# A change to a kernel

A Trainium2 kernel in raw Bass. Each change is traced through the code before it is run; then its result is given, and at the end why.

## The inputs

From the reference program:

~~~python
kernel_name = 'mk_decoder_postln_d2_seqx_r8_d1acb9'
~~~

The reference program's inputs, by name, type and shape:

~~~text
x: float32 [16, 128, 256]
ctx_2048: float32 [16, 128, 256]
L0_attn_W_in: float32 [256, 1156]
L0_attn_conv_w: float32 [640, 4]
L0_attn_conv_b: float32 [640]
L0_attn_dt_bias: float32 [4]
L0_attn_A_log: float32 [4]
L0_attn_D: float32 [4]
L0_attn_norm_w: float32 [512]
L0_attn_W_out: float32 [512, 256]
L0_xattn_Wq: float32 [512, 256]
L0_xattn_Wk: float32 [256, 64]
L0_xattn_Wv: float32 [256, 64]
L0_xattn_Wsk: float32 [256, 64]
L0_xattn_Wsv: float32 [256, 64]
L0_xattn_Wo: float32 [256, 256]
L0_ffn_weight: float8_e4m3fn [256, 256]
L0_ffn_weight_scale: float32 []
L0_ffn_input_scale: bfloat16 []
L1_attn_W_Q: float32 [16, 128, 256]
L1_attn_W_K: float32 [16, 128, 256]
L1_attn_W_V: float32 [16, 128, 256]
L1_attn_W_O: float32 [16, 256, 128]
L1_xattn_time_decay: float32 [256]
L1_xattn_time_first: float32 [256]
L1_ffn_w1: float32 [1024, 256]
L1_ffn_g1: float32 [256]
L1_ffn_w2: float32 [1024, 256]
L1_ffn_g2: float32 [256]
L1_ffn_w3: float32 [256, 1024]
L1_ffn_g3: float32 [1024]
~~~

## The kernel

This version passes the check below. Parts that the changes do not touch are left out, as marked.

~~~python
from contextlib import ExitStack
import concourse.bass as bass
from concourse import mybir
F32 = mybir.dt.float32
BF16 = mybir.dt.bfloat16
I32 = mybir.dt.int32
U8 = mybir.dt.uint8
FP8 = mybir.dt.float8e4
ACT = mybir.ActivationFunctionType
ALU = mybir.AluOpType
AX_X = mybir.AxisListType.X
B, T, D = 16, 128, 256
# ... lines 13 to 18 left out
AH, AE = 16, 128
FF = 1024
KF = FF // 128
MASKED = -1e30
ROUND = 1.5 * 2.0 ** 23
ATANH_HALF = 0.5493061443340549
LN_EPS, SSM_EPS, RMS_EPS = 1e-5, 1e-5, 1e-8
class Step:
    def __init__(self, t, parity, peeled):
        self.t, self.parity, self.peeled = t, parity, peeled
    def due(self, lag):
        if self.peeled:
            return [(self.t - lag, (self.t - lag) % 2)] if 0 <= self.t - lag < B else []
        return [(self.t - lag, (self.parity - lag) % 2)]
def pipeline(eng, step, depth):
# ... lines 34 to 36 left out
    with eng.Fori(head // 2, B // 2) as pair:
# ... lines 38 to 40 left out
    for t in range(B, B + depth):
        step(Step(t, t % 2, True))
def need(eng, sem, value):
    if isinstance(value, int) and value <= 0:
        return
    eng.wait_ge(sem, value)
def decoder(nc, a):
# ... lines 48 to 53 left out
    with ctx:
# ... lines 55 to 59 left out
        x_res = sb("x_res", [128, B, D])
# ... lines 61 to 91 left out
        wkvd = sb("wkvd", [128, KD, 2])
        dec = sb("dec", [128, KD])
        eu = sb("eu", [128, KD])
        g12 = sb("g12", [128, 2, D])
        g3 = sb("g3", [128, FF])
        wt1 = sb("wt1", [128, KD, FF], BF16)
        wt2 = sb("wt2", [128, KD, FF], BF16)
        wt3 = sb("wt3", [128, KF, D], BF16)
        tern = sb("tern", [128, 3, 8])
        cf = sb("cf", [128, 3])
        big = sb("big", [128, 4 * AH * AE * KD])
        wqk_a = big[:, 0:2 * KD * AH * AE].rearrange("p (w k n) -> p w k n", w=2, k=KD)
        wv_a = big[:, 2 * KD * AH * AE:3 * KD * AH * AE].rearrange("p (k n) -> p k n", k=KD)
        wo_a = big[:, 3 * KD * AH * AE:].rearrange("p (h n) -> p h n", h=AH)
        raw = [big[:, n * 2048:(n + 1) * 2048] for n in range(3)]
        tmp_lt = big[:, 3 * 2048:4 * 2048]
        w8t = tmp_lt[:, 0:KD * D]
        w8m = tmp_lt[:, KD * D:KD * D + KD * D // 4].bitcast(U8)
        work = sb("work", [128, 13312])
        room = [0]
        def take(shape, dt=F32):
# ... lines 113 to 118 left out
            assert room[0] <= 13312, room[0]
# ... lines 120 to 134 left out
        s_big = sem("s_big")
        s_out = sem("s_out")
        PREP_STEPS = 21
        ln_names = ["mamba", "cross", "fp8", "causal", "wkv", "ffn"]
        ln_sum = {n: sem(f"ln_sum_{n}") for n in ln_names}
        ln_rstd = {n: sem(f"ln_rstd_{n}") for n in ln_names}
        ln_done = {n: sem(f"ln_done_{n}") for n in ln_names}
# ... lines 142 to 149 left out
        def ln_power(pool, ph, i, p, kept=2):
            need(pool, ln_sum[ph], 3 * i + 3)
            need(pool, ln_done[ph], i + 1 - kept)
            settle(pool)
            nc.gpsimd.tensor_scalar(rstd[:, p, 0:1], mv[:, p, 1:2], LN_EPS, 1.0, ALU.add, ALU.mult)\
# ... lines 155 to 158 left out
        def ln_apply(dve, ph, i, p):
            need(dve, ln_rstd[ph], 2 * i + 2)
            nc.vector.tensor_scalar(x_res[:, i, :] if isinstance(i, int) else x_res[:, bass.ds(i, 1), :],
                                    res[:, p, :] if isinstance(i, int) else res[:, p:p + 1, :],
                                    mv[:, p, 0:1], rstd[:, p, 1:2],
                                    ALU.subtract, ALU.mult).then_inc(ln_done[ph], 1)
# ... lines 165 to 175 left out
        dts = take([4, B, NH])
        dt = take([B, NH])
        a_dt = take([B, NH])
# ... lines 179 to 188 left out
        xT_all = big[:, 8192:8192 + B * D].rearrange("p (i k t) -> p i k t", i=B, k=KD)
# ... lines 190 to 211 left out
        def mamba_sync(sp):
            def step(st):
# ... lines 214 to 217 left out
                if st.peeled and st.t == 1:
# ... lines 219 to 223 left out
        def mamba_tensor(pe):
            def step(st):
# ... lines 226 to 231 left out
                for i, p in st.due(2):
                    if st.peeled and st.t == 2:
# ... lines 234 to 240 left out
                    need(pe, ln_sum["mamba"], 3 * i - 5)
# ... lines 242 to 260 left out
                if st.peeled and st.t == 1:
                    need(pe, m_all, 16)
                    for s in range(B):
# ... lines 264 to 268 left out
                for i, p in st.due(3):
                    if st.peeled and st.t == 3:
                        need(pe, s_wout, 4)
                    need(pe, m_yte, i + 1)
                    need(pe, ln_sum["mamba"], 3 * i - 2)
                    need(pe, m_mix, 5 * i + 6 if not isinstance(i, int) else min(5 * i + 6, 5 * B))
# ... lines 275 to 288 left out
        def mamba_scalar(act):
            def step(st):
# ... lines 291 to 314 left out
                if st.peeled and st.t == 1:
                    r = bank[5][:, 0:B * NH].rearrange("p (i h) -> p i h", i=B)
# ... lines 317 to 333 left out
        def mamba_gpsimd(pool):
            def step(st):
                if st.peeled and st.t == 1:
                    need(pool, m_sp, 4)
                    nc.gpsimd.tensor_tensor(dt, dts[:, 1, :, :], dts[:, 3, :, :], ALU.add).then_inc(m_dt, 1)
                    need(pool, m_dt, 1)
                    nc.gpsimd.tensor_tensor(a_dt, dt, neg_a[:, :].unsqueeze(1).to_broadcast([128, B, NH]), ALU.mult).then_inc(m_dt, 1)
# ... lines 341 to 347 left out
                for i, p in st.due(2):
                    need(pool, m_sq, i + 1)
                    need(pool, ln_sum["mamba"], 3 * i - 5)
                    settle(pool)
                    nc.gpsimd.tensor_scalar(ms[:, p, 1:2], ms[:, p, 0:1], 1.0 / DI, SSM_EPS, ALU.mult, ALU.add).then_inc(m_rs, 1)
                    need(pool, m_rs, 2 * i + 1)
                    nc.gpsimd.tensor_tensor(ms[:, p, 2:3], ms[:, p, 1:2], half[:, 0:1], ALU.pow).then_inc(m_rs, 1)
                for i, p in st.due(3):
                    ln_power(pool, "mamba", i, p)
            pipeline(pool, step, 3)
        def mamba_vector(dve):
            def step(st):
# ... lines 360 to 371 left out
                for i, p in st.due(1):
                    need(dve, m_ev, 9 * i + 7)
                    for k in range(3):
                        for c in range(NCH):
                            if k > 0:
                                need(dve, m_conv, 15 * i + NCH * (k - 1) + c + 1)
                            nc.vector.scalar_tensor_tensor(cv[:, p, c, :], pad[:, p, c, 1 + k:1 + k + T], conv_w[:, c, k:k + 1],
                                                           cv[:, p, c, :], ALU.mult, ALU.add).then_inc(m_conv, 1)
                    need(dve, m_ev, 9 * i + 9)
                    need(dve, m_yg, i - 1)
                    nc.vector.scalar_tensor_tensor(zg[:, p, :], ez[:, p, :], 1.0, zc[:, p, :], ALU.add, ALU.mult).then_inc(m_zg, 1)
                for i, p in st.due(3):
                    need(dve, m_o, i + 1)
                    need(dve, m_rs, 2 * i + 2)
                    need(dve, ln_done["mamba"], i - 1)
                    nc.vector.scalar_tensor_tensor(res[:, p:p + 1, :], bank[6][:, 256:512].unsqueeze(1), ms[:, p, 2:3], row(x_res, i),
                                                   ALU.mult, ALU.add).then_inc(ln_sum["mamba"], 1)
                    ln_stats(dve, "mamba", i, p)
# ... lines 390 to 395 left out
                for i, p in st.due(1):
                    need(dve, m_th, i + 1)
                    need(dve, m_c, 3 * i - 3)
                    nc.vector.scalar_tensor_tensor(bcT[0:64, p, 0, :], ev[0:64, p, 4, :], 1.0, cv[0:64, p, 4, :], ALU.add, ALU.mult)\
                        .then_inc(m_silu, 1)
                    nc.vector.scalar_tensor_tensor(bcT[0:64, p, 1, :], ev[64:128, p, 4, :], 1.0, cv[64:128, p, 4, :], ALU.add, ALU.mult)\
                        .then_inc(m_silu, 1)
                    nc.vector.scalar_tensor_tensor(u[:, p, :, :], ev[:, p, 0:4, :], 1.0, cv[:, p, 0:4, :], ALU.add, ALU.mult)\
                        .then_inc(m_silu, 1)
                for i, p in st.due(4):
                    ln_apply(dve, "mamba", i, p)
                if st.peeled and st.t == 2:
# ... lines 408 to 459 left out
        def cross_sync(sp):
            sp.wait_ge(ln_done["mamba"], B)
# ... lines 462 to 469 left out
        def cross_tensor(pe):
            pe.wait_ge(ln_done["mamba"], B)
# ... lines 472 to 484 left out
            def scores_t(live, unit):
                s, c, j = unit // 4, unit // 2 % 2, 2 * (unit % 2)
                for i, p in live:
                    need(pe, c_ex, 16 * i + 2 * unit - 2)
                    if unit == 1:
                        need(pe, c_kte, upto(2 * i + 4, 2 * B))
# ... lines 491 to 501 left out
            def weighted_values(live, s):
                for i, p in live:
                    need(pe, c_ex, 16 * i + 8 * s + 8)
                    need(pe, c_ve, upto(i + 2, B))
# ... lines 506 to 511 left out
            def outputs_transposed(live, s):
                for i, p in live:
                    if s == 0:
                        need(pe, c_pve, 2 * i + 2)
                        need(pe, c_mte, upto(2 * i + 3, 2 * B))
# ... lines 517 to 522 left out
            def step(st):
                new, first, second, third = st.due(0), st.due(1), st.due(2), st.due(3)
# ... lines 525 to 552 left out
                for i, p in new:
# ... lines 554 to 563 left out
                for i, p in new:
# ... lines 565 to 575 left out
                outputs_transposed(third, 1)
                scores_t(second, 4)
                scores(first, 4)
                for i, p in first:
                    need(pe, c_pe, upto(2 * i + 4, 2 * B))
                    for s in range(2):
                        for k in range(KD):
                            last = nc.tensor.matmul(bank[6][:, 64 * s:64 * s + 64], xcT[:, p, 2 * s + k, :], wkv_x[:, s, k, 64:128],
                                                    start=k == 0, stop=k == 1)
                    last.then_inc(c_v, 1)
                scores_t(second, 5)
                scores(first, 5)
                weighted_values(second, 0)
                for i, p in third:
                    need(pe, c_on, 4 * i + 4)
                    for k in range(KD):
                        last = nc.tensor.transpose(bank[7][:, k * T:(k + 1) * T], on[:, k * 128:(k + 1) * 128], ident[:, :])
                    last.then_inc(c_nt, 1)
                scores_t(second, 6)
                scores(first, 6)
                for i, p in third:
                    need(pe, c_nte, i + 1)
                    for k in range(KD):
                        last = nc.tensor.matmul(bank[7][:, 0:D], onT[:, k, :], wo_x[:, k, :], start=k == 0, stop=k == 1)
                    last.then_inc(c_wo, 1)
# ... lines 601 to 606 stand in the diff
            def weights(live, unit):
                s, c, j = unit // 4, unit // 2 % 2, 2 * (unit % 2)
                for i, p in live:
                    if unit % 4 == 0:
                        need(act, c_pv, 2 * i - 1 + s)
                    need(act, c_st, 8 * i + unit + 1)
                    for b in range(2):
                        nc.scalar.activation(pT[s][:, c, :, j + b, :], bank[2 + j + b][:, :].rearrange("p (g t) -> p g t", g=4), ACT.Exp)\
# ... lines 615 to 624 stand in the diff
                        need(act, c_mt, 2 * i + n + 1)
                        nc.scalar.copy(qmT[:, 8 * n:8 * n + 8, :], bankb[7 - n].rearrange("p (h t) -> p h t", h=8)).then_inc(c_mte, 1)
                weights(second, 0)
                for i, p in new:
                    need(act, c_xt, i + 1)
                    need(act, c_v, i - 1)
                    nc.scalar.copy(xcT[:, p, KD:2 * KD, :], bank[6][:, 0:D].rearrange("p (k t) -> p k t", k=KD)).then_inc(c_xte, 1)
                weights(second, 1)
                weights(second, 2)
                for i, p in new:
                    need(act, c_pj, i + 1)
                    need(act, c_sp, 10 * i)
                    nc.scalar.activation(q_f, bank[6][:, 0:D], ACT.Copy, scale=float(XD) ** -0.5).then_inc(c_pe, 1)
                    nc.scalar.copy(k_f, bank[6][:, D:D + 128].rearrange("p (s g d) -> p s g d", s=2, g=XG)).then_inc(c_pe, 1)
                weights(second, 3)
                weights(second, 4)
                for i, p in first:
                    need(act, c_v, i + 1)
                    need(act, c_pv, 2 * i - 2)
                    nc.scalar.copy(v_tok[:, p, :, :, 0:XD], bank[6][:, 0:128].rearrange("p (s g d) -> p s g d", s=2, g=XG)).then_inc(c_ve, 1)
                weights(second, 5)
                weights(second, 6)
                for i, p in third:
                    need(act, c_nt, i + 1)
# ... lines 649 to 654 stand in the diff
            def step(st):
                for i, p in st.due(0):
                    need(pool, c_xt, i - 1)
                    need(pool, ln_done["mamba"], i + 1)
                    settle(pool)
                    nc.gpsimd.tensor_copy(xs_c[:, p:p + 1, :], row(x_res, i)).then_inc(c_xs, 1)
                    q_h = q_f.rearrange("p (h d) -> p h d", d=XD)
                    q_rh = q_r.rearrange("p (h d) -> p h d", d=XD)
                    need(pool, c_pe, 2 * i + 1)
                    need(pool, c_mt, 2 * i - 2)
                    settle(pool)
                    nc.gpsimd.tensor_copy(q_tok[:, p, :, 0:3 * XD].rearrange("p h (n d) -> p h n d", d=XD),
                                          q_h.unsqueeze(2).to_broadcast([128, XH, 3, XD])).then_inc(c_sp, 1)
                    need(pool, c_sp, 10 * i + 1)
                    settle(pool)
                    nc.gpsimd.tensor_tensor(q_rh, q_h, q_tok[:, p, :, 0:XD], ALU.subtract).then_inc(c_sp, 1)
                    need(pool, c_sp, 10 * i + 2)
                    settle(pool)
                    nc.gpsimd.tensor_copy(q_tok[:, p, :, 3 * XD:5 * XD].rearrange("p h (n d) -> p h n d", d=XD),
                                          q_rh.unsqueeze(2).to_broadcast([128, XH, 2, XD])).then_inc(c_sp, 1)
                    need(pool, c_sp, 10 * i + 3)
                    settle(pool)
                    nc.gpsimd.tensor_tensor(q_tok[:, p, :, 5 * XD:6 * XD], q_rh, q_tok[:, p, :, 3 * XD:4 * XD], ALU.subtract).then_inc(c_sp, 1)
                    k_h = k_f.rearrange("p s g d -> p (s g) d")
                    k_rh = k_r.rearrange("p s g d -> p (s g) d")
                    k_t = k_tok[:, :, :, 0, :].rearrange("p s g n -> p (s g) n")
                    k_u = k_tok[:, :, :, 1, :].rearrange("p s g n -> p (s g) n")
                    need(pool, c_pe, 2 * i + 2)
                    need(pool, c_kt, 2 * i)
                    settle(pool)
                    nc.gpsimd.tensor_copy(k_t[:, :, 0:XD], k_h).then_inc(c_sp, 1)
                    nc.gpsimd.tensor_copy(k_t[:, :, 3 * XD:7 * XD].rearrange("p g (n d) -> p g n d", d=2 * XD)[:, :, :, 0:XD],
                                          k_h.unsqueeze(2).to_broadcast([128, 2 * XG, 2, XD])).then_inc(c_sp, 1)
                    need(pool, c_sp, 10 * i + 6)
                    settle(pool)
                    nc.gpsimd.tensor_tensor(k_rh, k_h, k_t[:, :, 0:XD], ALU.subtract).then_inc(c_sp, 1)
                    need(pool, c_sp, 10 * i + 7)
                    settle(pool)
                    nc.gpsimd.tensor_copy(k_t[:, :, XD:7 * XD].rearrange("p g (n d) -> p g n d", d=3 * XD)[:, :, :, 0:XD],
                                          k_rh.unsqueeze(2).to_broadcast([128, 2 * XG, 2, XD])).then_inc(c_sp, 1)
                    need(pool, c_sp, 10 * i + 8)
                    settle(pool)
                    nc.gpsimd.tensor_tensor(k_t[:, :, 2 * XD:3 * XD], k_rh, k_t[:, :, XD:2 * XD], ALU.subtract).then_inc(c_sp, 1)
                    need(pool, c_sp, 10 * i + 9)
                    settle(pool)
                    nc.gpsimd.tensor_copy(k_u[:, :, 0:6 * XD], k_t[:, :, 0:6 * XD]).then_inc(c_sp, 1)
# ... lines 701 to 706 stand in the diff
                n, j = unit // 2, 2 * (unit % 2)
                for i, p in live:
                    need(dve, c_s, 8 * i + unit + 1)
                    for b in range(2):
                        nc.vector.tensor_reduce(mx[:, p, 2 * n:2 * n + 2, j + b], bank[b][:, :].rearrange("p (g k) -> p g k", g=2),
                                                AX_X, ALU.max).then_inc(c_mx, 1)
            def own_terms(live, s):
                half_h = slice(16 * s, 16 * s + 16)
                for i, p in live:
                    need(dve, c_mx, 16 * i + 8 * s + 8)
                    need(dve, c_qt, 2 * i + 2)
                    mx_h = mx[:, p, 4 * s:4 * s + 4, :].rearrange("p g j -> p (g j)")
                    part = [q_tok[:, p, half_h, OWN_TERM + n] for n in range(3)]
                    nc.vector.tensor_tensor(own[:, 0, half_h], neg_pos[:, half_h], mx_h, ALU.subtract).then_inc(c_qmm, 1)
                    nc.vector.tensor_tensor(part[0], neg_pos[:, half_h], mx_h, ALU.subtract).then_inc(c_qmm, 1)
                    need(dve, c_qmm, 10 * i + 5 * s + 2)
                    nc.vector.tensor_tensor(own[:, 1, half_h], own[:, 0, half_h], part[0], ALU.subtract).then_inc(c_qmm, 1)
                    nc.vector.tensor_tensor(part[1], own[:, 0, half_h], part[0], ALU.subtract).then_inc(c_qmm, 1)
                    need(dve, c_qmm, 10 * i + 5 * s + 4)
                    nc.vector.tensor_tensor(part[2], own[:, 1, half_h], part[1], ALU.subtract).then_inc(c_qmm, 1)
            def over_sums(live, s):
                for i, p in live:
                    o = bank[7][:, :].rearrange("p (j g d) -> p j g d", j=XR, d=32)
                    need(dve, c_ot, 2 * i + s + 1)
                    need(dve, c_nt, i)
                    nc.vector.reciprocal(rc[:, s, :, :].unsqueeze(3), o[:, :, :, XD:XD + 1]).then_inc(c_on, 1)
# ... lines 733 to 741 left out
            def step(st):
# ... lines 743 to 748 left out
                    need(dve, c_s, 8 * i)
                    for n in range(2):
                        need(dve, c_qt, 2 * i + n + 1)
                        nc.vector.tensor_copy(qT[:, 8 * n:8 * n + 8, :], bankb[n].rearrange("p (h t) -> p h t", h=8)).then_inc(c_qte, 1)
                for i, p in second:
                    need(dve, c_mt, 2 * i + 2)
                    nc.vector.tensor_copy(q_tok[:, p, :, OWN_TERM:QR], own_pos[:, :, :]).then_inc(c_own, 1)
                maxima(first, 0)
                for i, p in st.due(4):
                    ln_apply(dve, "cross", i, p)
                maxima(first, 1)
                over_sums(third, 0)
                maxima(first, 2)
                maxima(first, 3)
                own_terms(first, 0)
                over_sums(third, 1)
                maxima(first, 4)
                maxima(first, 5)
                values_out(second, 0)
                maxima(first, 6)
                for i, p in third:
                    need(dve, c_wo, i + 1)
                    need(dve, ln_done["cross"], i - 1)
                    nc.vector.tensor_tensor(res[:, p:p + 1, :], bank[7][:, 0:D].unsqueeze(1), row(x_res, i), ALU.add)\
                        .then_inc(ln_sum["cross"], 1)
                    ln_stats(dve, "cross", i, p)
# ... lines 775 to 780 stand in the diff
        f_e = take([D])
        f_s = take([D])
        f_q = take([D], BF16)
        f_qT = take([KD, T], BF16)
        GR, GW = 4, 4 * AE
        a_x = take([2, D])
        a_xT = take([2, KD, T])
        a_q = take([AH, T])
        a_k = take([AH, T])
        a_v = take([AH, AE])
        a_p = take([2, 4, T])
        a_pT = take([2, 4, T])
        a_z = take([AH, T])
        a_m = take([2, 4])
        a_sum = take([2, 4])
        a_r = take([2, 4])
        SEG = T + 1
        w_x = take([1, D])
        w_yT = take([KD, T])
        free_in = w_in[:, :, :].rearrange("p a b -> p (a b)")
        free_out = w_out[:, :, :].rearrange("p a b -> p (a b)")
        W4 = 2 * KD * SEG
        w_in4 = free_in[:, 0:W4].rearrange("p (a k s) -> p a k s", a=2, k=KD)
        w_sum = free_in[:, W4:2 * W4].rearrange("p (a k s) -> p a k s", a=2, k=KD)
        w_dec = free_in[:, 2 * W4:3 * W4].rearrange("p (a k s) -> p a k s", a=2, k=KD)
# ... lines 806 to 843 left out
        def middle_tensor(pe):
            pe.wait_ge(ln_done["cross"], B)
            bank7b = bank[7][:, :].bitcast(BF16)
            def step(st):
                lin, proj, attn, wkv = st.due(0), st.due(1), st.due(2), st.due(3)
                if st.peeled and st.t == 1:
                    pe.wait_ge(s_big, 64)
# ... lines 851 to 857 left out
                for n in range(GR + 3):
# ... lines 859 to 867 left out
                    for i, p in proj if n < GR else []:
# ... lines 869 to 872 left out
                        for w in range(2):
                            for j in range(4):
                                h = 4 * n + j
                                for k in range(KD):
                                    last = nc.tensor.matmul(bank[1 + w][:, j * T:(j + 1) * T], wqk_a[:, w, k, h * AE:(h + 1) * AE],
# ... lines 878 to 894 left out
                    for i, p in proj if 2 <= n <= GR + 1 else []:
                        need(pe, a_ve, 4 * i + n - 2)
                        for k in range(KD):
                            last = nc.tensor.matmul(bank[3][:, :], a_xT[:, p, k, :], wv_a[:, k, (n - 2) * GW:(n - 1) * GW],
# ... lines 899 to 920 left out
                    for i, p in wkv if n == 3 else []:
                        need(pe, w_xs, i + 1)
                        need(pe, ln_sum["fp8"], upto(3 * i + 10, 3 * B))
                        need(pe, a_xte, upto(i + 3, B))
# ... lines 925 to 934 left out
        def middle_scalar(act):
            act.wait_ge(ln_done["cross"], B)
            bank7b = bank[7][:, :].bitcast(BF16)
            def step(st):
                lin, proj, attn, wkv = st.due(0), st.due(1), st.due(2), st.due(3)
                if st.peeled and st.t == 2:
# ... lines 941 to 975 left out
        def middle_gpsimd(pool):
            pool.wait_ge(ln_done["cross"], B)
            nc.gpsimd.memset(w_in4.rearrange("p a k s -> p (a k) s")[:, :, 0:1], 0.0).then_inc(w_set, 1)
            nc.gpsimd.memset(w_dec.rearrange("p a k s -> p (a k) s")[:, :, 0:1], 0.0).then_inc(w_set, 1)
            def step(st):
# ... lines 981 to 983 left out
                for n in range(GR):
# ... lines 985 to 988 left out
                    for i, p in wkv if n == 1 else []:
                        need(pool, w_xt, i)
                        need(pool, ln_done["causal"], i + 1)
# ... lines 992 to 995 left out
                for i, p in lin:
                    need(pool, a_xt, i - 1)
                    need(pool, ln_done["fp8"], i + 1)
# ... lines 999 to 1003 left out
        def middle_vector(dve):
            dve.wait_ge(ln_done["cross"], B)
# ... lines 1006 to 1009 left out
            def quantise(i):
# ... lines 1011 to 1020 left out
                nc.vector.tensor_tensor(f_s, f_c[:, 0, :], f_e, ALU.add).then_inc(f_quant, 1)
                need(dve, f_quant, 6 * i + 5)
                nc.vector.tensor_tensor(f_q, f_s, f_e, ALU.subtract).then_inc(f_quant, 1)
            def recurrence(i, p):
# ... lines 1025 to 1029 left out
                nc.vector.tensor_tensor_scan(w_sum.rearrange("p a b c -> p (a b c)"), w_dec.rearrange("p a b c -> p (a b c)"),
                                             w_in4.rearrange("p a b c -> p (a b c)"), 0.0, ALU.mult, ALU.add).then_inc(w_kv, 1)
                need(dve, w_kv, 6 * i + 2)
                for k in range(KD):
                    nc.vector.scalar_tensor_tensor(w_nd[:, :, k, :], w_in4[:, :, k, 1:SEG], eu[:, k:k + 1], w_sum[:, :, k, 0:T],
                                                   ALU.mult, ALU.add).then_inc(w_kv, 1)
                need(dve, w_kv, 6 * i + 4)
                nc.vector.reciprocal(w_nd[:, 1, :, :], w_nd[:, 1, :, :]).then_inc(w_kv, 1)
# ... lines 1038 to 1040 left out
            def step(st):
                lin, proj, attn, wkv = st.due(0), st.due(1), st.due(2), st.due(3)
                for i, p in wkv:
                    need(dve, a_o, i + 1)
                    need(dve, ln_done["causal"], i)
                    nc.vector.tensor_tensor(res[:, LNC:LNC + 1, :], bank[6][:, 0:D].unsqueeze(1), row(x_res, i), ALU.add)\
                        .then_inc(ln_sum["causal"], 1)
                    ln_stats(dve, "causal", i, LNC, 1)
                for n in range(GR + 1):
# ... lines 1050 to 1058 left out
                    for i, p in attn if n < GR else []:
                        need(dve, a_ex, 16 * i + 4 * n + 4)
                        need(dve, a_nm, 4 * i + n - 1)
                        nc.vector.reciprocal(a_r[:, n % 2, :], a_sum[:, n % 2, :]).then_inc(a_rc, 1)
# ... lines 1063 to 1072 left out
                    for i, p in lin if n == 2 else []:
                        need(dve, f_o, i + 1)
                        need(dve, ln_done["fp8"], i)
                        nc.vector.scalar_tensor_tensor(res[:, LN8:LN8 + 1, :], bank[7][:, 0:D].unsqueeze(1), s_x[:, 2:3], row(x_res, i),
                                                       ALU.mult, ALU.add).then_inc(ln_sum["fp8"], 1)
# ... lines 1078 to 1080 left out
                for i, p in wkv:
                    recurrence(i, p)
                    need(dve, w_yt, i + 1)
                    need(dve, ln_done["wkv"], i)
                    nc.vector.tensor_tensor(res[:, LNW:LNW + 1, :], bank[7][:, 0:D].unsqueeze(1), row(x_res, i), ALU.add)\
# ... lines 1086 to 1090 left out
        MSX, RSX, AM1, AM2, RC1, RC2, F1, F2, HF1, HF2, MSH, RSH, AMH, AH_, RCH, FH = range(16)
# ... lines 1092 to 1099 left out
        g_hg = take([2, FF])
# ... lines 1101 to 1107 left out
        g_t = sem("g_t")
# ... lines 1109 to 1113 left out
        g_rh = sem("g_rh")
        g_g3 = sem("g_g3")
        g_am = sem("g_am")
        g_fh = sem("g_fh")
        g_hz = sem("g_hz")
# ... lines 1119 to 1122 left out
        def ffn_sync(sp):
            sp.wait_ge(ln_done["wkv"], B)
            def step(st):
                for i, p in st.due(0):
                    need(sp, ln_done["ffn"], i + 1)
                    sp.dma_start(row(a["out"], i), row(x_res, i)).then_inc(s_out, 16)
            pipeline(sp, step, 0)
            sp.wait_ge(s_out, 16 * B)
        def ffn_tensor(pe):
            pe.wait_ge(ln_done["wkv"], B)
            bank0, bank5 = bank[0][:, :].bitcast(BF16), bank[5][:, :].bitcast(BF16)
            def step(st):
                for i, p in st.due(1):
# ... lines 1136 to 1139 left out
                    last.then_inc(g_t, 1)
# ... lines 1141 to 1146 left out
                for i, p in st.due(1):
# ... lines 1148 to 1150 left out
                    for w, wt in enumerate((wt1, wt2)):
                        for n in range(2):
                            for k in range(KD):
                                last = nc.tensor.matmul(bank[1 + 2 * w + n][:, :], g_qT[:, p, 2 * w + k, :], wt[:, k, n * 512:(n + 1) * 512],
                                                        start=k == 0, stop=k == 1)
                    last.then_inc(g_up, 1)
                for i, p in st.due(4):
                    need(pe, g_the, i + 1)
                    need(pe, ln_sum["ffn"], 3 * i - 2)
                    for k in range(KF):
                        last = nc.tensor.matmul(bank[6][:, 0:D], g_hqT[:, k, :], wt3[:, k, :], start=k == 0, stop=k == KF - 1)
                    last.then_inc(g_dn, 1)
            pipeline(pe, step, 4)
        def ffn_scalar(act):
            act.wait_ge(ln_done["wkv"], B)
            bank0, bank5 = bank[0][:, :].bitcast(BF16), bank[5][:, :].bitcast(BF16)
            def step(st):
# ... lines 1168 to 1180 left out
                for i, p in st.due(1):
                    need(act, g_t, i + 1)
# ... lines 1183 to 1188 left out
                for i, p in st.due(3):
                    need(act, g_hz, i + 1)
                    need(act, g_th, i - 1)
                    nc.scalar.activation(g_hq[:, p, :], g_hg[:, p, :], ACT.Identity, bias=less_round[:, 0:1]).then_inc(g_hi, 1)
                for i, p in st.due(2):
                    need(act, g_hh, 3 * i + 3)
                    need(act, g_fh, 4 * i - 4)
                    need(act, g_mh, i)
                    nc.scalar.activation(g_junk, g_h[:, p, :], ACT.Square, accum_out=g_sc[:, p, MSH:MSH + 1]).then_inc(g_mh, 1)
            pipeline(act, step, 4)
        def ffn_gpsimd(pool):
            pool.wait_ge(ln_done["wkv"], B)
            def step(st):
                for i, p in st.due(0):
                    need(pool, g_ms, i + 1)
                    settle(pool)
                    nc.gpsimd.tensor_scalar(g_sc[:, p, RSX:RSX + 1], g_sc[:, p, MSX:MSX + 1], 1.0 / D, RMS_EPS, ALU.mult, ALU.add).then_inc(g_rs, 1)
                    need(pool, g_rs, 2 * i + 1)
                    nc.gpsimd.tensor_tensor(g_sc[:, p, MSX:MSX + 1], g_sc[:, p, RSX:RSX + 1], half[:, 0:1], ALU.pow).then_inc(g_rs, 1)
                for i, p in st.due(2):
                    need(pool, g_hh, 3 * i + 3)
                    need(pool, g_hi, i - 1)
                    nc.gpsimd.tensor_tensor(g_hg[:, p, :], g_h[:, p, :], g3[:, :], ALU.mult).then_inc(g_g3, 1)
                    need(pool, g_mh, i + 1)
                    settle(pool)
                    nc.gpsimd.tensor_scalar(g_sc[:, p, RSH:RSH + 1], g_sc[:, p, MSH:MSH + 1], 1.0 / FF, RMS_EPS, ALU.mult, ALU.add).then_inc(g_rh, 1)
                    need(pool, g_rh, 2 * i + 1)
                    nc.gpsimd.tensor_tensor(g_sc[:, p, MSH:MSH + 1], g_sc[:, p, RSH:RSH + 1], half[:, 0:1], ALU.pow).then_inc(g_rh, 1)
                for i, p in st.due(4):
                    ln_power(pool, "ffn", i, p)
            pipeline(pool, step, 4)
        def ffn_vector(dve):
            dve.wait_ge(ln_done["wkv"], B)
            def col(p, n, m=1):
                return g_sc[:, p, n:n + m]
            def step(st):
                for i, p in st.due(2):
                    need(dve, g_ex, 4 * i + 4)
                    need(dve, g_mh, i - 1)
                    need(dve, g_g3, i - 1)
                    for n in range(2):
                        nc.vector.scalar_tensor_tensor(g_h[:, p, n * 512:(n + 1) * 512], bank[1 + n][:, :], col(p, F1),
# ... lines 1231 to 1269 stand in the diff
                for i, p in st.due(4):
                    need(dve, g_dn, i + 1)
                    need(dve, g_fh, 4 * i + 4)
                    need(dve, ln_done["ffn"], i - 1)
                    nc.vector.scalar_tensor_tensor(res[:, p:p + 1, :], bank[6][:, 0:D].unsqueeze(1), col(p, FH), row(x_res, i),
                                                   ALU.mult, ALU.add).then_inc(ln_sum["ffn"], 1)
                    ln_stats(dve, "ffn", i, p)
                for i, p in st.due(5):
                    ln_apply(dve, "ffn", i, p)
            pipeline(dve, step, 5)
        MAMBA_LOADS, MAMBA_READY = 10, 10
        LATER_LOADS = 25
        s_neg = sem("s_neg")
        s_tern = sem("s_tern")
        s_tot = sem("s_tot")
        s_log = sem("s_log")
        s_dec = sem("s_dec")
        s_clamp = sem("s_clamp")
        def prepare_mamba_vector(dve):
            dve.wait_ge(s_const, 16 * MAMBA_LOADS)
            dve.wait_ge(s_neg, 1)
            nc.vector.tensor_scalar(neg_a[:, :], neg_a[:, :], -1.0, None, ALU.mult).then_inc(s_ready, 1)
            nc.vector.tensor_scalar(conv_w[:, :, :], conv_w[:, :, :], 0.5, None, ALU.mult).then_inc(s_ready, 1)
            nc.vector.tensor_scalar(conv_b[:, :], conv_b[:, :], 0.5, None, ALU.mult).then_inc(s_ready, 1)
            for h in range(NH):
                nc.vector.tensor_scalar(d_eye[:, h, :], ident[:, :], d_row[:, h:h + 1], None, ALU.mult).then_inc(s_ready, 1)
        def prepare_vector(dve):
            dve.wait_ge(s_later, 16 * LATER_LOADS)
            steps = [0]
            def link(ins):
                steps[0] += 1
                ins.then_inc(s_tern, 1)
                dve.wait_ge(s_tern, steps[0])
            for m in range(3):
                link(nc.vector.tensor_reduce(tern[:, m, 0:1], raw[m], AX_X, ALU.add, apply_absolute_value=True))
            assert steps[0] == 3
            nc.vector.tensor_scalar(eu[:, :], wkvd[:, :, 1], 60.0, -60.0, ALU.min, ALU.max).then_inc(s_clamp, 1)
            bits = w8[:, :, :].rearrange("p a b -> p (a b)").bitcast(U8)
            link(nc.vector.tensor_scalar(w8m[:, :], bits, 0x7F, None, ALU.bitwise_and))
            link(nc.vector.tensor_scalar(w8t[:, :], w8m[:, :], 120.0, None, ALU.is_ge))
            link(nc.vector.scalar_tensor_tensor(w8m[:, :], w8t[:, :], -8.0, bits, ALU.mult, ALU.add))
            link(nc.vector.scalar_tensor_tensor(w8b[:, :, :].rearrange("p a b -> p (a b)"), w8t[:, :], 1.0, w8m[:, :].bitcast(FP8),
                                                ALU.add, ALU.mult))
            link(nc.vector.tensor_copy(s_x[:, 0:1], s_xb[:, :]))
            link(nc.vector.reciprocal(s_x[:, 1:2], s_x[:, 0:1]))
            link(nc.vector.tensor_tensor(s_x[:, 2:3], s_x[:, 0:1], s_w[:, :], ALU.mult))
            dve.wait_ge(s_tot, 1)
            link(nc.vector.tensor_scalar(tern[:, :, 1], bank[7][:, 0:3], 1.0 / (D * FF), None, ALU.mult))
            link(nc.vector.tensor_scalar(tern[:, :, 2], tern[:, :, 1], 1e-8, ATANH_HALF, ALU.add, ALU.mult))
            link(nc.vector.tensor_scalar(tern[:, :, 3], tern[:, :, 2], -1.0, None, ALU.mult))
# ... lines 1320 to 1333 stand in the diff
        def prepare_scalar(act):
            act.wait_ge(s_later, 16 * LATER_LOADS)
            nc.scalar.activation(dec[:, :], wkvd[:, :, 0], ACT.Exp).then_inc(s_dec, 1)
            act.wait_ge(s_clamp, 1)
            nc.scalar.activation(eu[:, :], eu[:, :], ACT.Exp).then_inc(s_dec, 1)
            act.wait_ge(s_dec, 2)
            nc.scalar.activation(dec[:, :], dec[:, :], ACT.Exp, scale=-1.0).then_inc(s_dec, 1)
            act.wait_ge(s_tern, 11)
            nc.scalar.activation(tern[:, :, 4], tern[:, :, 1], ACT.Ln, bias=1.0).then_inc(s_log, 1)
            nc.scalar.activation(tern[:, :, 5], tern[:, :, 1], ACT.Ln, bias=1.0, scale=-1.0).then_inc(s_log, 1)
        @block.sync
        def _(sp):
            for dst, src in ((w_in, "W_in"), (ident, "ident"), (le, "le"), (gt, "gt"), (ones, "ones"),
                             (conv_w, "conv_w"), (conv_b, "conv_b"), (dt_bias, "dt_bias")):
                sp.dma_start(dst[tuple(slice(None) for _ in dst.shape)], a[src]).then_inc(s_const, 16)
            sp.dma_start(neg_a[:, :], a["A_log"].to_broadcast([128, NH])).then_inc(s_const, 16)
            sp.dma_start(d_row[:, :], a["D"].to_broadcast([128, NH])).then_inc(s_const, 16)
            mamba_sync(sp)
            cross_sync(sp)
            sp.wait_ge(ln_done["cross"], B)
            sp.dma_start(wo_a, a["WO"]).then_inc(s_big, 16)
            middle_sync(sp)
            ffn_sync(sp)
        @block.gpsimd
        def _(pool):
            nc.gpsimd.memset(half[:, :], -0.5).then_inc(s_ready, 1)
            nc.gpsimd.memset(less_round[:, :], -ROUND).then_inc(s_ready, 1)
            nc.gpsimd.memset(pad[:, :, :, 0:4].rearrange("p a b c -> p (a b) c"), 0.0).then_inc(s_ready, 1)
            for dst, src in ((identb, "identb"), (mask_q, "mask_q"), (mask_k, "mask_k"), (mask_c, "mask_c"), (wq_x, "x_Wq"),
                             (wkv_x, "x_Wkv"), (wo_x, "x_Wo"), (w8, "W8"), (wkvd, "wkvd")):
                pool.dma_start(dst[tuple(slice(None) for _ in dst.shape)], a[src]).then_inc(s_later, 16)
            for dst, src in ((q_tok[:, 0, :, :], "q_init"), (q_tok[:, 1, :, :], "q_init"), (k_tok[:, :, :, :, :], "k_init"),
                             (own_pos[:, :, :], "own_pos"), (v_init[:, 0, :, :, :], "v_init"), (v_init[:, 1, :, :, :], "v_init"),
                             (neg_pos[:, :], "neg_pos"), (raw[0], "w1"), (raw[1], "w2"), (raw[2], "w3")):
                pool.dma_start(dst, a[src]).then_inc(s_later, 16)
            for dst, src in ((s_w[:, :], "ws"), (s_xb[:, :], "is"), (g12[:, 0, :], "g1"), (g12[:, 1, :], "g2"), (g3[:, :], "g3")):
                pool.dma_start(dst, a[src].to_broadcast(list(dst.shape))).then_inc(s_later, 16)
            pool.dma_start(s_x[:, 0:1], a["ws"].to_broadcast([128, 1])).then_inc(s_later, 16)
            pool.wait_ge(s_ready, MAMBA_READY)
            pool.wait_ge(s_const, 16 * MAMBA_LOADS)
            mamba_gpsimd(pool)
            pool.wait_ge(s_later, 16 * LATER_LOADS)
            cross_gpsimd(pool)
            middle_gpsimd(pool)
            ffn_gpsimd(pool)
        @block.scalar
        def _(act):
            act.wait_ge(s_const, 16 * MAMBA_LOADS)
            nc.scalar.activation(neg_a[:, :], neg_a[:, :], ACT.Exp).then_inc(s_neg, 1)
            act.wait_ge(s_ready, MAMBA_READY)
            mamba_scalar(act)
            prepare_scalar(act)
            cross_scalar(act)
            middle_scalar(act)
            ffn_scalar(act)
        @block.tensor
        def _(pe):
            pe.wait_ge(s_const, 16 * MAMBA_LOADS)
# ... lines 1392 to 1398 stand in the diff
        @block.vector
        def _(dve):
            prepare_mamba_vector(dve)
            dve.wait_ge(s_ready, MAMBA_READY)
            mamba_vector(dve)
            prepare_vector(dve)
            cross_vector(dve)
            middle_vector(dve)
            ffn_vector(dve)
def constants(np, bf16):
    n = np.arange(128)
    eye = np.eye(128, dtype=np.float32)
    delta = n[:, None] - n[None, :]
    near = [np.where((delta >= 0) & (delta < w), 0.0, MASKED).astype(np.float32) for w in (64, 32)]
    causal = np.where(delta >= 0, 0.0, MASKED).astype(np.float32)
    slope = (2.0 ** (-8.0 * np.arange(XH) / XH)).astype(np.float32)
    slope_pos = slope[None, :] * n[:, None].astype(np.float32)
    def parts(m):
        one = m.astype(bf16)
        two = (m - one.astype(np.float32)).astype(bf16)
        return np.stack([one, two, (m - one.astype(np.float32) - two.astype(np.float32)).astype(bf16)], -1)
    own = parts(-slope_pos)
    q = np.zeros((128, XH, 64), bf16)
    q[:, :, 6 * XD:6 * XD + 3] = parts(slope)
    q[:, :, 6 * XD + 3:6 * XD + 6] = own
# ... lines 1424 to 1436 left out
def kernel(**inputs):
# ... lines 1438 to 1446 left out
    def channel_major(x):
        return x.reshape(B, T, KD, 128).transpose(3, 0, 2, 1).reshape(128, B, KD * T)
    kv = [np.concatenate([chunks(w["L0_xattn_" + k]), chunks(w["L0_xattn_" + v])], -1) for k, v in (("Wsk", "Wsv"), ("Wk", "Wv"))]
    arrays = {
# ... lines 1451 to 1457 left out
        "WQ": chunks(w["L1_attn_W_Q"].reshape(AH * AE, D).T), "WK": chunks(w["L1_attn_W_K"].reshape(AH * AE, D).T),
        "WV": chunks(w["L1_attn_W_V"].reshape(AH * AE, D).T), "WO": w["L1_attn_W_O"].transpose(2, 0, 1),
        "wkvd": np.stack([w["L1_xattn_time_decay"].reshape(KD, 128).T, w["L1_xattn_time_first"].reshape(KD, 128).T], -1),
# ... lines 1461 to 1468 left out
    aps["out"] = nc.dram_tensor("out", (128, B, D), F32, kind="ExternalOutput").ap()
# ... lines 1470 to 1472 left out
~~~

## The check

Each version is built for the chip and then run in the instruction-level simulator with its race detector on. The run must end, and the outputs must be finite and agree with the reference within bounds. A version can fail by a data race, a semaphore race, a deadlock, NaN or inf, wrong values, a read of memory that it has not written, or a refusal by the build. The simulator fills memory that was never written with NaN and refuses most reads of bytes that still belong to an earlier tile.

## Change 1, to the kernel above

~~~diff
--- before.py
+++ after.py
@@ -601,6 +601,8 @@
                 scores_t(second, 7)
                 scores(first, 7)
                 weighted_values(second, 1)
+                if st.peeled and st.t == 0:
+                    prepare_tensor(pe)
             pipeline(pe, step, 3)
         def cross_scalar(act):
             act.wait_ge(ln_done["mamba"], B)
@@ -615,10 +617,6 @@
                             .then_inc(c_ex, 1)
             def step(st):
                 new, first, second, third = st.due(0), st.due(1), st.due(2), st.due(3)
-                if st.peeled and st.t in (1, 2, 3):
-                    act.wait_ge(s_tern, PREP_STEPS)
-                    dst, src = ((wqk_a[:, 0, :, :], "WQ"), (wqk_a[:, 1, :, :], "WK"), (wv_a, "WV"))[st.t - 1]
-                    act.dma_start(dst, a[src]).then_inc(s_big, 16)
                 for i, p in second:
                     need(act, c_st, 8 * i)
                     for n in range(2):
@@ -649,6 +647,10 @@
                     need(act, c_wo, i)
                     nc.scalar.copy(onT.rearrange("p a b -> p (a b)"), bank[7][:, 0:D]).then_inc(c_nte, 1)
                 weights(second, 7)
+                if st.peeled and 3 <= st.t <= 5:
+                    act.wait_ge(s_tern, PREP_STEPS)
+                    dst, src = ((wqk_a[:, 0, :, :], "WQ"), (wqk_a[:, 1, :, :], "WK"), (wv_a, "WV"))[st.t - 3]
+                    act.dma_start(dst, a[src]).then_inc(s_big, 16)
             pipeline(act, step, 3)
         def cross_gpsimd(pool):
             pool.wait_ge(ln_done["mamba"], B)
@@ -701,6 +703,12 @@
                 for i, p in st.due(3):
                     ln_power(pool, "cross", i, p)
             pipeline(pool, step, 3)
+        def ternary_weights(dve, m):
+            need(dve, s_tern, PREP_STEPS - 6 + 2 * m)
+            nc.vector.tensor_scalar(tmp_lt, raw[m], tern[:, m, 3:4], None, ALU.is_lt).then_inc(s_tern, 1)
+            need(dve, s_tern, PREP_STEPS - 6 + 2 * m + 1)
+            nc.vector.scalar_tensor_tensor((wt1, wt2, wt3)[m][:, :, :].rearrange("p a b -> p (a b)"), raw[m], tern[:, m, 2:3], tmp_lt,
+                                           ALU.is_gt, ALU.subtract).then_inc(s_tern, 1)
         def cross_vector(dve):
             dve.wait_ge(ln_done["mamba"], B)
             def maxima(live, unit):
@@ -775,6 +783,8 @@
                 maxima(first, 7)
                 own_terms(first, 1)
                 values_out(second, 1)
+                if st.peeled and st.t < 3:
+                    ternary_weights(dve, st.t)
             pipeline(dve, step, 4)
         room[0] = 0
         f_c = take([1, D])
@@ -1231,39 +1241,48 @@
                                                        g_h2[:, p, n * 512:(n + 1) * 512], ALU.mult, ALU.mult).then_inc(g_hh, 1)
                     need(dve, g_hh, 3 * i + 2)
                     nc.vector.scalar_tensor_tensor(g_h[:, p, :], g_e[:, p, :], 1.0, g_h[:, p, :], ALU.add, ALU.mult).then_inc(g_hh, 1)
-                for i, p in st.due(3):
+                old, new = st.due(3), st.due(0)
+                for i, p in old:
                     need(dve, g_g3, i + 1)
                     nc.vector.tensor_reduce(col(p, AMH), g_hg[:, p, :], AX_X, ALU.max, apply_absolute_value=True).then_inc(g_am, 1)
-                    need(dve, g_am, i + 1)
-                    need(dve, g_rh, 2 * i + 2)
-                    nc.vector.tensor_scalar(col(p, AH_), col(p, AMH), col(p, MSH), 1e-4, ALU.mult, ALU.max).then_inc(g_fh, 1)
-                    need(dve, g_fh, 4 * i + 1)
-                    nc.vector.reciprocal(col(p, RCH), col(p, AH_)).then_inc(g_fh, 1)
-                    need(dve, g_fh, 4 * i + 2)
-                    nc.vector.tensor_scalar(col(p, RCH), col(p, RCH), col(p, MSH), 127.0, ALU.mult, ALU.mult).then_inc(g_fh, 1)
-                    nc.vector.tensor_scalar(col(p, FH), col(p, AH_), cf[:, 2:3], 1.0 / 127.0, ALU.mult, ALU.mult).then_inc(g_fh, 1)
-                    need(dve, g_fh, 4 * i + 3)
-                    nc.vector.tensor_scalar(g_hg[:, p, :], g_hg[:, p, :], col(p, RCH), ROUND, ALU.mult, ALU.add).then_inc(g_hz, 1)
-                for i, p in st.due(0):
+                for i, p in new:
                     need(dve, g_rs, 2 * i + 2)
                     need(dve, g_qz, 4 * i)
                     for w in range(2):
                         nc.vector.scalar_tensor_tensor(g_x[:, w:w + 1, :], row(x_res, i), col(p, MSX), g12[:, w:w + 1, :],
                                                        ALU.mult, ALU.mult).then_inc(g_gx, 1)
+                for i, p in old:
+                    need(dve, g_am, i + 1)
+                    need(dve, g_rh, 2 * i + 2)
+                    nc.vector.tensor_scalar(col(p, AH_), col(p, AMH), col(p, MSH), 1e-4, ALU.mult, ALU.max).then_inc(g_fh, 1)
+                for i, p in new:
                     need(dve, g_gx, 5 * i + 2)
                     nc.vector.tensor_reduce(col(p, AM1, 2), g_x, AX_X, ALU.max, apply_absolute_value=True).then_inc(g_gx, 1)
+                for i, p in old:
+                    need(dve, g_fh, 4 * i + 1)
+                    nc.vector.reciprocal(col(p, RCH), col(p, AH_)).then_inc(g_fh, 1)
+                for i, p in new:
                     need(dve, g_gx, 5 * i + 3)
                     nc.vector.tensor_scalar(col(p, AM1, 2), col(p, AM1, 2), 1e-4, 1.0 / 127.0, ALU.max, ALU.mult).then_inc(g_gx, 1)
+                for i, p in old:
+                    need(dve, g_fh, 4 * i + 2)
+                    nc.vector.tensor_scalar(col(p, RCH), col(p, RCH), col(p, MSH), 127.0, ALU.mult, ALU.mult).then_inc(g_fh, 1)
+                    nc.vector.tensor_scalar(col(p, FH), col(p, AH_), cf[:, 2:3], 1.0 / 127.0, ALU.mult, ALU.mult).then_inc(g_fh, 1)
+                for i, p in new:
                     need(dve, g_gx, 5 * i + 4)
                     need(dve, g_hh, 3 * i - 4)
                     nc.vector.reciprocal(col(p, RC1, 2), col(p, AM1, 2)).then_inc(g_gx, 1)
                     nc.vector.tensor_tensor(col(p, F1, 2), col(p, AM1, 2), cf[:, 0:2], ALU.mult).then_inc(g_f, 1)
+                for i, p in old:
+                    need(dve, g_fh, 4 * i + 3)
+                    nc.vector.tensor_scalar(g_hg[:, p, :], g_hg[:, p, :], col(p, RCH), ROUND, ALU.mult, ALU.add).then_inc(g_hz, 1)
+                for i, p in new:
                     need(dve, g_f, 2 * i + 1)
                     nc.vector.tensor_scalar(col(p, HF1, 2), col(p, F1, 2), 0.5, None, ALU.mult).then_inc(g_f, 1)
                     need(dve, g_gx, 5 * i + 5)
-                    need(dve, g_t, i - 1)
                     for w in range(2):
                         nc.vector.tensor_scalar(g_x[:, w, :], g_x[:, w, :], col(p, RC1 + w), ROUND, ALU.mult, ALU.add).then_inc(g_qz, 1)
+                    need(dve, g_t, i - 1)
                     for w in range(2):
                         need(dve, g_qz, 4 * i + 1 + w)
                         nc.vector.tensor_scalar(g_q[:, p, w, :], g_x[:, w, :], ROUND, None, ALU.subtract).then_inc(g_qz, 1)
@@ -1320,14 +1339,9 @@
             dve.wait_ge(s_log, 2)
             link(nc.vector.tensor_tensor(cf[:, :], tern[:, :, 4], tern[:, :, 5], ALU.subtract))
             link(nc.vector.tensor_scalar(cf[:, :], cf[:, :], 0.5, None, ALU.mult))
-            for m, wt in enumerate((wt1, wt2, wt3)):
-                link(nc.vector.tensor_scalar(tmp_lt, raw[m], tern[:, m, 3:4], None, ALU.is_lt))
-                link(nc.vector.scalar_tensor_tensor(wt[:, :, :].rearrange("p a b -> p (a b)"), raw[m], tern[:, m, 2:3], tmp_lt,
-                                                    ALU.is_gt, ALU.subtract))
-            assert steps[0] == PREP_STEPS
+            assert steps[0] == PREP_STEPS - 6
         def prepare_tensor(pe):
             pe.wait_ge(s_tern, 3)
-            pe.wait_ge(ln_done["mamba"], B)
             for m in range(3):
                 last = nc.tensor.matmul(bank[7][:, m:m + 1], ones[:, :], tern[:, m, 0:1], start=True, stop=True)
             last.then_inc(s_tot, 1)
@@ -1392,7 +1406,6 @@
             pe.wait_ge(s_ready, MAMBA_READY)
             mamba_tensor(pe)
             pe.wait_ge(s_later, 16 * LATER_LOADS)
-            prepare_tensor(pe)
             cross_tensor(pe)
             middle_tensor(pe)
             ffn_tensor(pe)
~~~

### Trace

1. The hunks, in order.
   - `cross_tensor` step: adds `if st.peeled and st.t == 0: prepare_tensor(pe)` after `weighted_values(second, 1)`. It touches bank 7, `tern`, `s_tern`, `s_tot`.
   - `cross_scalar` step: removes the weight DMAs at t in (1, 2, 3) from the head.
   - `cross_scalar` step: adds them at the tail under `3 <= st.t <= 5`. They touch `big` (`wqk_a`, `wv_a`), `s_big`, `s_tern`.
   - New `ternary_weights(dve, m)`: `tmp_lt`, `raw[m]`, `tern`, `wt1..wt3`, `s_tern`.
   - `cross_vector` step: calls it for t < 3.
   - `ffn_vector`: interleaves due(3) and due(0) and moves the `g_t` wait below the `g_x` rounding.
   - `prepare_vector`: drops the ternary loop, and its final count becomes 15.
   - `prepare_tensor`: drops the `ln_done["mamba"]` wait.
   - Tensor block: drops `prepare_tensor(pe)` before `cross_tensor(pe)`.

2. Hunk 1, operands and bank. The matmuls write `bank[7][:, m:m + 1]` from `ones` and `tern[:, m, 0:1]` after `s_tern >= 3`. At t = 0 only `new` holds an item (due(1) to due(3) are empty when peeled), so the printed users of bank 7, namely `third`, `second` and `bankb[7 - n]`, have no trips. The dropped `ln_done["mamba"]` wait is repeated as the first line of `cross_tensor`. No conflict on bank 7 follows from the printed lines.

3. Hunk 1, position. Can the tensor queue reach the end of step 0 before `s_tot` is raised? Who needs `s_tot`? `prepare_vector` contains `dve.wait_ge(s_tot, 1)` and stands before `cross_vector` on its queue. Counting its links: 3 reduces; `bitwise_and`, `is_ge`, two `scalar_tensor_tensor`, copy, reciprocal and product make 10. Link 11, the first after the `s_tot` wait, writes `tern[:, :, 1]`. So `s_tern` stays at 10 until the tensor queue raises `s_tot`.

4. Who needs link 11? `prepare_scalar` has `act.wait_ge(s_tern, 11)` and stands before `cross_scalar(act)` in the scalar block. The Trainium skill's PSUM page states that the scalar and vector queues are strict FIFO, so no instruction of `cross_scalar` starts before link 11. That includes `nc.scalar.copy(xcT[:, p, KD:2 * KD, :], ...).then_inc(c_xte, 1)` and the two `c_pe` increments for item 0.

5. Does step 0 of `cross_tensor` need any of those? The tensor lines for `new` (554 to 563, 565 to 575) are left out, so the placement is taken from printed waits. In step t, `first` holds item t-1, and the tensor queue waits `need(pe, c_pe, upto(2 * i + 4, 2 * B))` with i = t-1, that is 2t + 2. At t = 1 this is 4: both copies `q_f` and `k_f` of items 0 and 1.
   - Those copies follow `need(act, c_pj, i + 1)` for the item in `new`, so `c_pj` must reach 2 before the tensor queue passes this point of step 1.
   - The tensor queue is in order, so item t's projection is issued in step t before this wait, or earlier. Item 0's therefore falls within step 0, ahead of the new call at the step's end.

6. Can item 0's projection start without the scalar engine? It fills `bank[6][:, 0:D]` and `bank[6][:, D:D + 128]`, which the scalar engine reads after `c_pj`. The same columns `bank[6][:, 0:D]` first hold the transposes that the scalar engine copies into `xcT` after `c_xt`. The projection's moving data is `xcT[:, p, ...]`, as the printed value matmul shows with `xcT[:, p, 2 * s + k, :]`, and it needs that copy both for its operand and to free the bank. The passing kernel must order it through `c_xte`; the wait itself lies in a left-out line.

7. The cycle in numbers, first trip, item 0.
   - Tensor: transposes raise `c_xt` to 1, then the queue stops for `c_xte`, which is 0 for the scalar copy.
   - Scalar: stopped in `prepare_scalar` at `s_tern >= 11`, value 10.
   - Vector: stopped in `prepare_vector` at `s_tot >= 1`, value 0.
   - `s_tot` is raised only after the tensor queue's step 0.
   In the version before, `prepare_tensor(pe)` ran ahead of `cross_tensor(pe)`, so `s_tot` came first. GpSimd can copy `xs_c` for item 0, but it then waits on `c_pe`, also scalar work. Nothing outside the ring breaks it.

8. Hunk 3, trips. Depth is 3, and lines 34 to 36, which set `head`, are left out. The loop starts at `head // 2` pairs, and peeled t = 3 is used before the change, so `head` is at least 4. If it is exactly 4, t = 4 and 5 run in the `Fori` with `peeled` false, and the "WK" and "WV" loads are never issued: `s_big` would stop at 32 while `pe.wait_ge(s_big, 64)` needs 64. The line that decides it is not printed, so this stays possible rather than shown.

9. Hunks 4, 5 and 7. `ternary_weights(dve, 0)` waits 15, raises 16, waits 16, raises 17; m = 1 waits 17 and 18; m = 2 waits 19 and 20 and ends at 21 = `PREP_STEPS`. The remaining links of `prepare_vector` are 10 plus three `tern` columns plus two on `cf`, which is 15 = 21 - 6, so the assert holds. `tmp_lt` is rewritten only after the previous reader has raised `s_tern`. The weight DMA waits 21, after the last read of `raw` and `tmp_lt`. These counts close.

10. Hunk 6. In `ffn_vector`, items t-3 and t have opposite parity, so their `g_sc` columns lie in different halves. The chains wait 4i + 1, 4i + 2, 4i + 3 on `g_fh` and 5i + 2 to 5i + 5 on `g_gx`, with the same increments per item as before. The moved `g_t` wait still precedes the writes of `g_q[:, p, w, :]`, the buffer read by the transposes that raise `g_t`; `g_x` is written and read on this queue and ordered by `g_gx` and `g_qz`. No fault appears here.

11. Weighing. The ring of step 7 involves the first item of the cross stage and holds on every schedule: tensor waits for scalar, scalar for vector, vector for tensor. It is met before the possible shortage of `s_big` in step 8, which would also hang. The forecast is a deadlock.

Verdict before the run: it deadlocks (chance of passing: 4 in 100).

### Result

The version deadlocked.

~~~text
DeadlockException: Deadlock detected!
simulate(): machine quiescent with 10 timeline(s) still parked — deadlock:
  Core 0: PE waits for ACT, ACT waits for DVE, DVE waits for PE.
  The program has branches, so an instruction said to be still to come may never run.
  Core 0: PE is stuck at I-3480 (EventSemaphore, just before kernel.py:568): c_xte (Sem152) is 0 and must be >= 1. ACT I-1704 (TensorCopy, kernel.py:629) would add 1, but comes 3 instructions after I-1700, where ACT is stuck; 7 more instructions would add to it.
  Core 0: ACT is stuck at I-1700 (Activation, kernel.py:1356): s_tern (Sem228) is 10 and must be >= 11. DVE I-8555 (TensorScalarPtr, kernel.py:1336) would add 1, but DVE is stuck at it; 10 more instructions would add to it.
  Core 0: DVE is stuck at I-8555 (TensorScalarPtr, kernel.py:1336): s_tot (Sem229) is 0 and must be >= 1. PE I-3492 (Matmult, kernel.py:1346) would add 1, but comes 11 instructions after I-3480, where PE is stuck.
  Core 0: SP is stuck at I-11140 (FusedRegOps, just before kernel.py:465): c_v (Sem156) is 0 and must be >= 1. PE I-3579 (Matmult, kernel.py:583) would add 1, but comes 89 instructions after I-3480, where PE is stuck; 7 more instructions wo
~~~

## Trying a fix

Step 7 found this ring: PE lacks c_xte >= 1, ACT holds at s_tern 10 of 11, DVE at s_tot 0 of 1. The repair must issue prepare_tensor before the first c_xte wait; directly after cross_tensor's ln_done["mamba"] wait, bank 7 is protected too.

~~~diff
--- before.py
+++ after.py
@@ -470,4 +470,5 @@
         def cross_tensor(pe):
             pe.wait_ge(ln_done["mamba"], B)
+            prepare_tensor(pe)
             def rows(j):
                 return slice(64 * (j % 2), 64 * (j % 2) + QR)
@@ -602,6 +603,4 @@
                 scores(first, 7)
                 weighted_values(second, 1)
-                if st.peeled and st.t == 0:
-                    prepare_tensor(pe)
             pipeline(pe, step, 3)
         def cross_scalar(act):
~~~

s_tot now needs only three vector reductions and finished mamba work, so the ring opens. Step 8's shortage of s_big is the main second risk. The message names eight PE instructions raising c_v: with two in the loop and one in the tail, five are peeled ones for t = 1 to 5. All three weight loads are then likely issued. The new vector order remains untested, but its printed counts close, so passing is likely. Chance of passing: 88 in 100.

The patched version passed the check.

The run confirms that the ring is gone; the patched version was not run on a chip. The patch cures it but gives up placing the matmuls behind step 0, in effect restoring their old order. "must issue `prepare_tensor` before the first `c_xte` wait" is too strong: by the printed lines `act.wait_ge(s_tern, 11)`, with the two `ACT.Ln` activations behind it, could instead move behind ACT's step-0 copies. That variant rests on left-out tensor lines. The peeled-step count guessed at left-out lines. No hunk is proven alone.

## Why change 1 failed

The rule: an in-order queue may not wait for an increment that stands behind work needing that same queue's later instructions. Before the change, `prepare_tensor(pe)` stood ahead of `cross_tensor(pe)`, so the tensor queue raised `s_tot` before it needed any scalar copy of the cross stage. The rule comes from the code and the message. A chip would hang too: the Trainium skill's page on debugging hangs names unsatisfiable semaphore waits as a cause.

The trace in hindsight. The forecast was right, and steps 3, 4 and 7 decided it. One detail of step 6 is false: in the printed value matmul `xcT[:, p, 2 * s + k, :]` stands in the `lhsT` place, so it is the stationary operand and not the moving data; the operand still needs the scalar copy, so the conclusion holds. Steps 5 and 6 rested on left-out tensor lines, inferring the `c_xte` wait from printed ones; the message confirms it. Step 8's doubt about `head` and `s_big` also rested on left-out lines. The patched version keeps `3 <= st.t <= 5` with the same `pe.wait_ge(s_big, 64)` and passed, so the shortage does not occur there in the simulator.

To carry over. When a producer block is moved from before a pipeline into its first step, list every in-order queue that waits on it, directly or through another engine, and check that none of those waits stands ahead of work that the first step needs before it reaches the moved block.
